# A change to a kernel

A Trainium2 kernel in raw Bass. Each change is traced through the code before it is run; then its result is given, and at the end why.

## The inputs

From the reference program:

~~~python
kernel_name = 'mk_vit_tower_cls_d1_tok_img1024_r4_bb9454'
~~~

The reference program's inputs, by name, type and shape:

~~~text
x: float32 [32, 3, 256, 256]
cls_tok: float32 [1, 1, 256]
L0_tok_scharr: float32 [2, 1, 3, 3]
L0_attn_w_qkv: float32 [256, 768]
L0_attn_b_qkv: float32 [768]
L0_attn_w_out: float32 [256, 256]
L0_attn_b_out: float32 [256]
L0_ffn_clip_x: float32 [1]
L0_ffn_clip_down: float32 [1]
L0_ffn_w_gate: float32 [704, 256]
L0_ffn_w_up: float32 [704, 256]
L0_ffn_w_down: float32 [256, 704]
~~~

## The kernel

This version passes the check below. Parts that the changes do not touch are left out, as marked.

~~~python
import concourse.bass as bass
from concourse import mybir
from contextlib import ExitStack
import numpy as np
B, CH, IMG, D = 32, 3, 256, 256
T = IMG + 1
H, HD = 16, 16
I = 704
P = 128
QT = IMG // P
KC = D // P
KT = 3
KW = P
# ... lines 14 to 20 left out
NS = len(Q_SLOT)
SR = NS * HD
S1, S0 = 0, T
SD = S0 + 1 - (S1 + P + 1)
GB, GR = 8, IMG // 8
GK = GR + 2
GRAY = (0.2989, 0.587, 0.114)
EPS = 1e-5
NEG = -1e30
QMAX = 127.0
MAGIC = 1.5 * 2.0 ** 23
IT = (I + P - 1) // P
IW = [min(P, I - P * k) for k in range(IT)]
TB = 512
NB = B * IMG // TB
C_ID, C_SEL = 0, P
C_MS = C_SEL + 2 * P
C_BAND = C_MS + P
C_END = C_BAND + 3 * GR
def gst_row(dx, i):
    return GR * dx + i if i < GR else 3 * GR + 2 * dx + i - GR
def shape_constants():
# ... lines 43 to 50 left out
    for dy in range(3):
        for dx in range(3):
            for r in range(GR):
                c[gst_row(dx, r + dy), C_BAND + GR * dy + r] = 1.0
    return c
def head_at(i):
    return 8 * (i % 2) + i // 2
def vit_tower(nc, x, cls_tok, scharr, w_qkv, b_qkv, w_out, b_out, clip_x, clip_down,
# ... lines 59 to 65 stand in the diff
            return ctx.enter_context(nc.sbuf_tensor(name, shape, dt))
        def sem(name):
            return ctx.enter_context(nc.semaphore(name))
        h2 = sb("h2", [P, B * QT, D])
        mean2 = sb("mean2", [P, B * QT])
        rstd2 = sb("rstd2", [P, B * QT])
        colmax = sb("colmax", [P, B * QT + 1])
        tab = sb("tab", [P, P])
        ident = tab[:, C_ID:C_ID + P]
        ident_b = sb("ident_b", [P, P], bf16)
        half = sb("half", [P, QT])
        one = sb("one", [P, P])
        crow = sb("crow", [1, D])
        cstat = sb("cstat", [1, 6 + 2])
        wgT, wuT = sb("wgT", [P, KC, I], bf16), sb("wuT", [P, KC, I], bf16)
        wdT = sb("wdT", [P, IT, D], bf16)
        wsc = [sb("wg_sc", [P, IT]), sb("wu_sc", [P, IT]), sb("wd_sc", [P, KC])]
        winv = [sb("wg_inv", [P, IT]), sb("wu_inv", [P, IT]), sb("wd_inv", [P, KC])]
        sd_row = sb("sd_row", [P, D])
# ... lines 85 to 98 stand in the diff
        kpart = sb("kpart", [P, 3, KC, T], bf16)
        qpart = sb("qpart", [P, 3, KC, IMG], bf16)
        mask_s = sb("mask_s", [P, QT, P], bf16)
        wqkv = sb("wqkv", [P, KC, 3 * D])
        wop = sb("wop", [P, KC, D])
        bo_row = sb("bo_row", [P, D])
        bqk = sb("bqk", [P, 6])
        bq4 = sb("bq4", [P, KC])
        bv_row = sb("bv_row", [P, D])
        taps = sb("taps", [3 * GK, 2, 3])
        cw = sb("cw", [3 * GK, 2, GR])
# ... lines 110 to 115 left out
        habs = sb("habs", [P, QT, 2, IMG])
# ... lines 117 to 130 left out
        x2 = sb("x2", [P, QT, D])
        wo = x2
        cls_row, cls_hat = xhat[0:1, 0, :], xhat[0:1, 1, :]
# ... lines 134 to 136 left out
        kst = [sb(f"kst{i}", [SR + 2, H, T], bf16) for i in range(2)]
        qst = [sb(f"qst{i}", [SR + 2, H, IMG], bf16) for i in range(2)]
        vaug = [sb(f"vaug{i}", [P, KT, H, 32]) for i in range(2)]
# ... lines 140 to 144 left out
        early = yun[:, 0, 0:C_END - C_MS]
        yn = sb("yn", [P, KC, IMG])
        den = sb("den", [P, H * IMG // P])
        rec = sb("rec", [H, IMG])
        sel = sb("sel", [P, 2 * P])
        def pb(name, shape):
            return attention.enter_context(nc.psum_tensor(name, shape, fp32))
        SX = pb("SX", [P, 2, 512])
# ... lines 153 to 160 stand in the diff
        s_bq4 = sem("s_bq4")
        s_cst = sem("s_cst")
        s_crs = sem("s_crs")
# ... lines 164 to 167 left out
        gray_step = sem("gray_step")
        gray_saved = sem("gray_saved")
        gst_loaded = sem("gst_loaded")
# ... lines 171 to 189 left out
        max_done = sem("max_done")
# ... lines 191 to 195 left out
        exp_done = sem("exp_done")
# ... lines 197 to 209 left out
        def wait(eng, s, b, per, k):
            if isinstance(b, int):
                if 0 <= b < B:
                    eng.wait_ge(s, b * per + k)
            else:
                eng.wait_ge(s, b * per + k)
# ... lines 216 to 222 left out
        LAST = 6
# ... lines 224 to 231 left out
                step(n, n % 2)
        def rows2(b):
# ... lines 234 to 240 stand in the diff
        w_pe, w_copied = sem("w_pe"), sem("w_copied")
        TW = [(w, k) for w in range(2) for k in range(IT)] + [(2, k) for k in range(KC)]
        def w_ready(w, k):
# ... lines 244 to 307 stand in the diff
                    sp.dma_start(qst[par][SR:SR + 2, 8 * half_:8 * half_ + 8, :], mpart[half_][:, :]
                                 ).then_inc(m_loaded[half_], 16)
            def step(n, par):
                bW, bC, bP, bS, bT, bO = n - 1, n - 2, n - 3, n - 4, n - 5, n - 6
                odd = 1 - par
                max_rows(bT, odd, 1)
                if valid(bO):
                    wait(sp, den_moved, bO, 64, 64)
                    for j in range(4):
                        sp.dma_start(yun[32 * j + HD:32 * j + 2 * HD, 0:4:2, :], yun[32 * j:32 * j + HD, 1:4:2, :]
                                     ).then_inc(y_moved, 16)
                    wait(sp, rec_done, bO, 1, 1)
                    wait(sp, rec_spread, bO - 1, 1, 1)
# ... lines 321 to 339 stand in the diff
                if valid(bS):
                    wait(sp, v_last, bS, 1, 1)
                    wait(sp, pv_done, bT - 1, 4, 4)
                    sp.dma_start(vaug[par][KW - 1:KW, KT - 1, :, 0:HD], vlast[:, :].rearrange("p (h d) -> p h d", d=HD)
                                 ).then_inc(v_placed[par], 16)
                if valid(bP):
                    wait(sp, sT_done, bT, 8, 8)
                    wait(sp, k_low, bP, 1, 1)
                    for s, i in enumerate(K_SLOT):
                        sp.dma_start(kst[odd][s:SR:NS, :, :], kpart[:, i, :, :]).then_inc(kst_loaded[odd], 16)
                if valid(bP):
                    wait(sp, q_low, bP, 1, 1)
                    for s, i in enumerate(Q_SLOT):
                        sp.dma_start(qst[odd][s:SR:NS, :, :], qpart[:, i, :, :]).then_inc(qst_loaded[odd], 16)
                if valid(bT):
                    wait(sp, yun_ready, bT, 2, 2)
# ... lines 356 to 361 stand in the diff
            count = [0]
            def fill(dst, value):
                nc.gpsimd.memset(dst, value).then_inc(s_init, 1)
                count[0] += 1
                pool.wait_ge(s_init, count[0])
            fill(yn[:, :, :], 0.0)
            fill(half[:, :], -0.5)
            fill(minus[:, :], -1.0)
            fill(one[:, :], 1.0)
# ... lines 371 to 385 stand in the diff
                    wait(pool, exp_done, b, 8, 2 * g + 2)
                    nc.gpsimd.tensor_tensor(tick[:, g, :], half[:, :], half[:, :], ALU.add).then_inc(ticked, 1)
# ... lines 388 to 390 left out
            def step(n, par):
                bC, bP, bS, bT, bO = n - 2, n - 3, n - 4, n - 5, n - 6
                select(bT, 1)
                if valid(bS):
                    wait(pool, v_first, bS, 2, 1)
                    row = vcls[:, :].rearrange("p (h d) -> p h d", d=HD)
                    unit = one[0:1, 0:HD].rearrange("p (o d) -> p o d", o=1).broadcast_to([1, H, HD])
                    nc.gpsimd.tensor_tensor(vaug[par][0:1, 0, :, 0:HD], row, unit, ALU.mult).then_inc(v_ready, 1)
# ... lines 399 to 412 left out
                if valid(bC):
                    wait(pool, ln1, bC, LN, LN)
                    wait(pool, xhat_done, bC - 1, 2, 2)
                    nc.gpsimd.tensor_tensor(rs1[:, :], ve1[:, :], half[:, :], ALU.pow).then_inc(rs1_step, 1)
                    nc.gpsimd.tensor_tensor(nmean[:, :], ag1[:, :, 0], minus[:, :], ALU.mult).then_inc(rs1_step, 1)
                    wait(pool, rs1_step, bC, 2, 2)
                    nc.gpsimd.tensor_tensor(nb1[:, :], nmean[:, :], rs1[:, :], ALU.mult).then_inc(rs1_done, 1)
# ... lines 420 to 430 left out
                if valid(n):
                    wait(pool, gray_scaled, n, 3, 3)
                    wait(pool, gray_saved, n - 1, 32, 32)
                    src = lambda c: xin[par][:, c, :, :]
# ... lines 435 to 447 stand in the diff
                    act.wait_ge(w_pe, i + 1)
                    if w < 2:
                        dst = (wgT, wuT)[w][:, :, P * k:P * k + IW[k]]
                        src = SX[:, i % 2, 0:2 * P].rearrange("p (c i) -> p c i", c=KC)[:, :, 0:IW[k]]
                        nc.scalar.activation(dst, src, ACT.Copy, bias=-MAGIC).then_inc(w_copied, 1)
                    else:
                        src = (SX, ST)[k]
                        nc.scalar.activation(wdT[:, 0:4, P * k:P * k + P],
                                             src[:, 0, :].rearrange("p (i o) -> p i o", o=P), ACT.Copy, bias=-MAGIC)
                        nc.scalar.activation(wdT[:, 4, P * k:P * k + P], src[:, 1, 0:P], ACT.Copy, bias=-MAGIC)
                        nc.scalar.activation(wdT[0:IW[-1], 5, P * k:P * k + P], src[0:IW[-1], 1, P:2 * P],
# ... lines 459 to 464 stand in the diff
                        wait(act, sT_done, b, 8, u + 1)
                        if u % 2 == 0:
# ... lines 467 to 470 left out
                        nc.scalar.activation(prob[:, g % 2, 2 * (u % 2):2 * (u % 2) + 2, 0:QEND],
                                             ST[:, :, 0:QEND], ACT.Exp).then_inc(exp_done, 1)
# ... lines 473 to 519 left out
                unnormalised(0)
                exponential(bT, 7)
# ... lines 522 to 527 stand in the diff
                    wait(act, xT_done, bC - 1, 1, 1)
                    for t in range(QT):
# ... lines 530 to 533 left out
                if valid(bC):
                    wait(act, xT_done, bC, 1, 1)
# ... lines 536 to 539 left out
                exponential(bS, 2)
                if valid(n):
# ... lines 542 to 559 stand in the diff
                    last = nc.vector.tensor_copy(
# ... lines 561 to 579 stand in the diff
            dve.wait_ge(s_cst, 2)
            nc.vector.tensor_scalar(cstat[:, 7:8], cstat[:, 7:8], EPS, None, ALU.add).then_inc(s_cst, 1)
            dve.wait_ge(s_crs, 1)
            nc.vector.tensor_scalar(cls_hat, cls_row, cstat[:, 6:7], cstat[:, 7:8],
# ... lines 584 to 589 stand in the diff
            nc.vector.tensor_tensor(vcls[:, :], G[0:1, 1, D:2 * D], bv_row[0:1, :], ALU.add).then_inc(s_kcls, 1)
            dve.wait_ge(s_kcls, 2)
            nc.vector.tensor_copy(kpart[:, 0, :, 0], kcls[:, 0, :]).then_inc(s_kcls, 1)
            dve.wait_ge(s_kcls, 3)
            nc.vector.tensor_tensor(kcls[:, 1, :], kcls[:, 0, :], kpart[:, 0, :, 0], ALU.subtract).then_inc(s_kcls, 1)
# ... lines 595 to 597 left out
            nc.vector.tensor_tensor(kpart[:, 2, :, 0], kcls[:, 1, :], kpart[:, 1, :, 0], ALU.subtract
                                    ).then_inc(s_prep, 1)
            dve.wait_ge(s_cpe, 3)
            nc.vector.tensor_tensor(crow[:, :], G[0:1, 1, 0:D], bo_row[0:1, :], ALU.add).then_inc(s_cst, 1)
# ... lines 602 to 619 stand in the diff
                    if u == 0:
                        wait(dve, mT_done, b - 1, 2, 2)
                    at = slice(2 * (u % 4), 2 * (u % 4) + 2)
                    nc.vector.tensor_reduce(mneg[:, 0, u // 4, 0, at], SX[:, :, S0:S0 + P + 1], AX.X, ALU.max,
                                            negate=True)
                    nc.vector.tensor_reduce(mneg[:, 1, u // 4, 0, at], SX[:, :, S1:S1 + T], AX.X, ALU.max,
                                            negate=True).then_inc(max_done, 1)
                    if u % 4 == 3:
                        m = mneg[:, :, u // 4, 0, :]
                        wait(dve, max_done, b, 8, u + 1)
# ... lines 630 to 633 left out
            def split(b, half_):
                if valid(b):
                    wait(dve, mT_done, b, 2, half_ + 1)
                    wait(dve, m_loaded[half_], b - 1, 16, 16)
                    nc.vector.tensor_copy(mpart[half_][:, :], M[1][0:H, 0:IMG]).then_inc(msplit, 1)
# ... lines 639 to 649 left out
            def edge_stats(b):
                if valid(b):
# ... lines 652 to 654 left out
                    for t in range(QT):
                        nc.vector.bn_aggr(ag1[:, t, :], st1[:, t, :]).then_inc(ln1, 1)
                    wait(dve, ln1, b, LN, 6)
                    nc.vector.tensor_scalar(ve1[:, :], ag1[:, :, 1], EPS, None, ALU.add).then_inc(ln1, 1)
            def edge_kept(b):
                if valid(b):
                    wait(dve, ln1, b, LN, 3)
                    nc.vector.tensor_tensor(h2[:, rows2(b), :], edge[:, :, :], bo2, ALU.add).then_inc(edge_saved, 1)
            def resid_stats(b):
                if valid(b):
# ... lines 665 to 670 left out
                    nc.vector.tensor_reduce(passed[:, 1:2], half[:, :], AX.X, ALU.max)
                    for t in range(QT):
                        nc.vector.bn_aggr(ag2[:, t, :], st2[:, t, :]).then_inc(ln2, 1)
# ... lines 674 to 704 stand in the diff
                split(bT, 1)
                maxima(bS, 0)
                if valid(bO):
                    wait(dve, den_moved, bO, 64, 64)
                    nc.vector.reciprocal(den[:, :], den[:, :]).then_inc(rec_done, 1)
# ... lines 710 to 712 left out
                if valid(bO):
# ... lines 714 to 716 left out
                    nc.vector.tensor_tensor(yn[:, :, :], yun[:, 0:4:2, :],
                                            G[:, 1, :].rearrange("p (c t) -> p c t", c=KC), ALU.mult
                                            ).then_inc(yn_done, 1)
                maxima(bS, 3)
                edge_tile(bC, 1)
                split(bS, 0)
# ... lines 723 to 728 stand in the diff
                    nc.vector.tensor_tensor(h2[:, rows2(bO), :], h2[:, rows2(bO), :],
                                            M[0][:, :].rearrange("p (t d) -> p t d", t=QT), ALU.add
# ... lines 731 to 733 left out
                if valid(bP):
# ... lines 735 to 738 left out
                    nc.vector.tensor_tensor(vlast[:, :], M[1][0:1, 0:D], bv_row[0:1, :], ALU.add).then_inc(v_last, 1)
# ... lines 740 to 745 left out
                if valid(bO):
                    wait(dve, rs2_done, bO, 1, 1)
                    for t in range(QT):
                        nc.vector.tensor_scalar(x2[:, t, :], h2[:, row_of(bO, t), :].rearrange("p o d -> p (o d)"),
                                                ag2[:, t, 0:1], rstd2[:, row_of(bO, t)],
                                                ALU.subtract, ALU.mult).then_inc(x2_step, 1)
                    wait(dve, x2_step, bO, XS, 2)
# ... lines 753 to 777 stand in the diff
                last = mm(G[:, 0, c:c + 1], cls_hat[:, P * c:P * c + P], one[0:1, 0:1], start=True, stop=True)
            last.then_inc(s_cpe, 1)
            pe.wait_ge(s_cst, 5)
# ... lines 781 to 788 left out
            for c in range(KC):
                last = mm(G[0:1, 1, D:2 * D], xT[:, c, 0:1], wqkv[:, c, 2 * D:3 * D], start=c == 0, stop=c == KC - 1)
            last.then_inc(s_cpe, 1)
            pe.wait_ge(s_cst, 6)
            pe.wait_ge(s_kcls, 2)
# ... lines 794 to 801 stand in the diff
                    pe.wait_ge(w_step, w_ready(w, k))
                    if i >= 2:
                        pe.wait_ge(w_copied, i - 1)
                    if w < 2:
                        for c in range(KC):
                            last = nc.tensor.transpose(SX[:, i % 2, P * c:P * c + IW[k]],
                                                       wraw[w][0:IW[k], k, P * c:P * c + P], ident[0:IW[k], 0:IW[k]])
                    else:
                        if k == 0:
                            pe.wait_ge(w_copied, i)
                        for j in range(IT):
                            last = nc.tensor.transpose((SX, ST)[k][0:IW[j], j // 4, P * (j % 4):P * (j % 4) + P],
                                                       wraw[w][:, k, P * j:P * j + IW[j]], ident)
                    last.then_inc(w_pe, 1)
            def step(n, par):
                bC, bP, bS, bT, bO = n - 2, n - 3, n - 4, n - 5, n - 6
                odd = 1 - par
                ends = isinstance(n, int)
# ... lines 820 to 952 left out
                def transposes():
                    if valid(bC):
                        wait(pe, xhat_done, bC, 2, 2)
# ... lines 956 to 958 left out
                        for c in range(KC):
                            for t in range(QT):
                                last = nc.tensor.transpose(M[0][:, IMG * c + P * t:IMG * c + P * t + P],
# ... lines 962 to 969 stand in the diff
                keys(0)
                scores(1)
                scores_t(bT, odd, 4)
                outputs(bT, odd, 1)
# ... lines 974 to 988 left out
                scores(5)
                scores_t(bS, par, 0)
# ... lines 991 to 1009 stand in the diff
        def sb(name, shape, dt=fp32):
            return ctx.enter_context(nc.sbuf_tensor(name, shape, dt))
        h_dram = nc.dram_tensor("h_dram", [NB, P, IT, TB], fp32, kind="Internal").ap()
# ... lines 1013 to 1020 left out
        NC = B
# ... lines 1022 to 1045 left out
        C_CLS, C_CLSQ, C_CLSH, C_PMAX = 11, 13, 14, 15
# ... lines 1047 to 1143 left out
        def _(pool):
# ... lines 1145 to 1149 left out
            def quantise(n, par):
                if on(n):
                    waitb(pool, xq_t, n - 2, 1, 1)
                    if n == 0:
                        pool.wait_ge(c_step, C_COEF)
                    for t in range(2, TT):
                        i = tile_of(n, t, 1)
                        nc.gpsimd.tensor_scalar(xi[par][:, t, :], h2f[:, tile_of(n, t, D)], rstd2[:, i], nbias[:, i],
                                                ALU.mult, ALU.add).then_inc(xquant, 1)
                    waitb(pool, xquant, n, 3, 2)
                    waitb(pool, xnorm_act, n, 2, 2)
                    nc.gpsimd.tensor_scalar(xb[par][:, :, :], xi[par][:, :, :], 1.0, 0.0,
                                            ALU.mult, ALU.add).then_inc(xquant, 1)
# ... lines 1163 to 1235 left out
        def _(dve):
            done = [0]
            def go(ins, at=None):
                ins.then_inc(c_step, 1)
                done[0] += 1
                assert at is None or at == done[0]
                dve.wait_ge(c_step, done[0])
# ... lines 1243 to 1271 left out
            def class_largest():
                nc.vector.tensor_reduce(pmax[0:IW[-1], NB, IT - 1:IT], hbc[0:IW[-1], IT - 1, :], AX.X, ALU.max,
                                        apply_absolute_value=True)
                go(nc.vector.tensor_reduce(pmax[:, NB, 0:IT - 1], hbc[:, 0:IT - 1, :], AX.X, ALU.max,
                                           apply_absolute_value=True), C_PMAX)
            def first(n, par):
                b = n - 2
                if on(b):
                    h = h_of(b, par)
                    def largest(k):
# ... lines 1282 to 1284 left out
                        last = nc.vector.tensor_reduce(pmax[:, b:b + 1, k:k + 1], h[:, k:k + 1, :], AX.X, ALU.max,
                                                       apply_absolute_value=True)
# ... lines 1287 to 1449 left out
~~~

## The check

Each version is built for the chip and then run in the instruction-level simulator with its race detector on. The run must end, and the outputs must be finite and agree with the reference within bounds. A version can fail by a data race, a semaphore race, a deadlock, NaN or inf, wrong values, a read of memory that it has not written, or a refusal by the build. The simulator fills memory that was never written with NaN and refuses most reads of bytes that still belong to an earlier tile.

## Change 1, to the kernel above

~~~diff
--- before.py
+++ after.py
@@ -59,7 +59,7 @@
               w_gate, w_up, w_down, table, out):
     fp32, bf16 = mybir.dt.float32, mybir.dt.bfloat16
     ALU, ACT, AX = mybir.AluOpType, mybir.ActivationFunctionType, mybir.AxisListType
-    gray_dram = nc.dram_tensor("gray_dram", [IMG + 2, IMG + 2], fp32, kind="Internal").ap()
+    gray_dram = [nc.dram_tensor(f"gray_dram{i}", [IMG + 2, IMG + 2], fp32, kind="Internal").ap() for i in range(2)]
     ctx = ExitStack()
     with ctx:
         def sb(name, shape, dt=fp32):
@@ -85,14 +85,13 @@
         clip = sb("clip", [P, 2])
         sg = sb("sg", [P, 2])
         LATE = 40
-        wraw = [h2[:, LATE:LATE + IT, :], h2[:, LATE + IT:LATE + 2 * IT, :],
-                h2[:, LATE + 2 * IT:LATE + 3 * IT, :].rearrange("p n d -> p (n d)")[:, 0:KC * I]
-                .rearrange("p (k i) -> p k i", k=KC)]
-        sdiag = h2[:, LATE + 3 * IT, :].rearrange("p (k q) -> p k q", k=KC)
         attention = ctx.enter_context(ExitStack())
         def sb(name, shape, dt=fp32):
             return attention.enter_context(nc.sbuf_tensor(name, shape, dt))
         xin = [sb(f"xin{i}", [P, CH, QT, IMG]) for i in range(2)]
+        wraw = [h2[:, LATE:LATE + IT, :], h2[:, LATE + IT:LATE + 2 * IT, :],
+                xin[0][:, :, :, :].rearrange("p c t w -> p (c t w)")[:, 0:KC * I].rearrange("p (k i) -> p k i", k=KC)]
+        sdiag = xin[1][:, 0, 0, :].rearrange("p (k q) -> p k q", k=KC)
         kqr = sb("kqr", [P, 3 * KC * T])
         kx, kr = [kqr[:, KC * T * i:KC * T * (i + 1)].rearrange("p (c t) -> p c t", c=KC) for i in range(2)]
         qx = kqr[:, 2 * KC * T:2 * KC * T + KC * IMG].rearrange("p (c t) -> p c t", c=KC)
@@ -153,8 +152,8 @@
         ST = pb("ST", [P, 2, 512])
         G = pb("G", [P, 2, 512])
         M = [pb(f"M{i}", [P, 512]) for i in range(2)]
-        s_const = sem("s_const")
-        s_wo = sem("s_wo")
+        s_tab, s_taps, s_qkv, s_bias = sem("s_tab"), sem("s_taps"), sem("s_qkv"), sem("s_bias")
+        s_late = sem("s_late")
         s_zero = sem("s_zero")
         s_init = sem("s_init")
         s_prep = sem("s_prep")
@@ -234,7 +233,8 @@
             return slice(2 * b, 2 * b + 2) if isinstance(b, int) else bass.ds(b * 2, 2)
         def row_of(b, t):
             return slice(2 * b + t, 2 * b + t + 1) if isinstance(b, int) else bass.ds(b * 2 + t, 1)
-        w_loaded = sem("w_loaded")
+        w_loaded = [sem(f"w_loaded{i}") for i in range(3)]
+        clip_loaded = sem("clip_loaded")
         sig_act = sem("sig_act")
         w_sd = sem("w_sd")
         w_step = sem("w_step")
@@ -244,64 +244,56 @@
             return w * (1 + 2 * 2 + 2 * IT) + (1 + 2 * 2 if w < 2 else 1 + 2) + 2 * (k + 1)
         W_READY = w_ready(2, KC - 1) + KC
         W_ALL = W_READY + 3
-        N_CONST, N_WO, N_INIT = 26, 10, 7 + 2 * (2 + KT - 1)
+        N_BIAS, N_LATE, N_FIRST, N_INIT = 9, 11, 4, 7 + 2 * (2 + KT - 1)
+        NW0, NW2 = 3, B + LAST - 2
         block = attention.enter_context(nc.Block())
         @block.sync
         def _(sp):
-            def const(dst, src, slow=False):
-                sp.dma_start(dst, src, allow_slow_non_contiguous=slow).then_inc(s_const, 16)
-            const(tab[:, :], table[:, 0:P])
-            const(sel[:, :], table[:, C_SEL:C_MS])
-            const(early, table[:, C_MS:C_END])
-            wqk_raw = habs[:, :, :, :].rearrange("p t f w -> p t (f w)")
-            const(wqk_raw, w_qkv.rearrange("(c p) n -> p c n", p=P)[:, :, 0:2 * D])
-            const(wqkv[:, :, 2 * D:], w_qkv.rearrange("(c p) n -> p c n", p=P)[:, :, 2 * D:])
-            const(wo[:, :, :], w_out.rearrange("(c p) n -> p c n", p=P))
-            for c in range(2 * KC):
-                const(bqk[:, c:c + 1], b_qkv[P * c:P * c + P].rearrange("(h d) -> d h", d=HD), slow=True)
-            const(bqk[:, 2 * KC:], b_qkv[2 * D:].rearrange("(c p) -> p c", p=P), slow=True)
-            const(bv_row[:, :], b_qkv[2 * D:3 * D].rearrange("(o n) -> o n", o=1).broadcast_to([P, D]))
-            for dx in range(3):
-                for f in range(2):
-                    tap = scharr[f, 0, :, dx].rearrange("(o n) -> o n", o=1)
-                    const(taps[GR * dx:GR * dx + GR, f, :], tap.broadcast_to([GR, 3]), slow=True)
-                    const(taps[3 * GR + 2 * dx:3 * GR + 2 * dx + 2, f, :], tap.broadcast_to([2, 3]), slow=True)
-            const(bo_row[:, :], b_out.rearrange("(o n) -> o n", o=1).broadcast_to([P, D]))
-            const(cls_row, cls_tok[0, :, :])
-            sp.wait_ge(s_init, N_INIT)
-            for j in range(4):
-                for e in range(2):
-                    at = 32 * j + HD * e
-                    sp.dma_start(wop[at:at + HD, :, :],
-                                 w_out.rearrange("(a c e b d) n -> a b e d c n", a=2, c=KC, e=2, b=2)[j % 2, j // 2, e]
-                                 ).then_inc(s_wo, 16)
-            for i in range(2):
-                sp.dma_start(vaug[i][KW - 1:KW, KT - 1, :, HD:HD + 1], one[0:1, 0:H], allow_slow_non_contiguous=True
-                             ).then_inc(s_wo, 16)
-            zero = yn[:, 0, :]
-            sp.dma_start(gray_dram[0:1, 0:IMG], zero[0:1, :]).then_inc(s_zero, 16)
-            sp.dma_start(gray_dram[IMG + 1:IMG + 2, 0:IMG], zero[0:1, :]).then_inc(s_zero, 16)
-            sp.dma_start(gray_dram[0:1, IMG:IMG + 2], zero[0:1, 0:2]).then_inc(s_zero, 16)
-            sp.dma_start(gray_dram[IMG + 1:IMG + 2, IMG:IMG + 2], zero[0:1, 0:2]).then_inc(s_zero, 16)
-            for col in (0, IMG + 1):
-                for t in range(QT):
-                    sp.dma_start(gray_dram[1 + P * t:1 + P * t + P, col:col + 1],
-                                 zero[:, 0:1], allow_slow_non_contiguous=True).then_inc(s_zero, 16)
-            sp.wait_ge(s_zero, 16 * 8)
             xv = x.rearrange("b c (t p) w -> b p c t w", p=P)
             def load_x(b, par):
                 src = xv[b] if isinstance(b, int) else xv[bass.ds(b, 1)].rearrange("o p c t w -> (o p) c t w")
                 for c in range(CH):
                     sp.dma_start(xin[par][:, c, :, :], src[:, c]).then_inc(x_loaded[par], 16)
             load_x(0, 0)
-            for src, dst in ((w_gate, wraw[0]), (w_up, wraw[1])):
-                sp.dma_start(dst[:, 0:IT - 1, :], src[0:P * (IT - 1)].rearrange("(k p) d -> p k d", p=P)
-                             ).then_inc(w_loaded, 16)
-                sp.dma_start(dst[0:IW[-1], IT - 1, :], src[P * (IT - 1):I]).then_inc(w_loaded, 16)
-            sp.dma_start(wraw[2][:, :, :], w_down.rearrange("(k p) i -> p k i", p=P)).then_inc(w_loaded, 16)
-            for i, c in enumerate((clip_x, clip_down)):
-                sp.dma_start(clip[:, i:i + 1], c.rearrange("(o n) -> o n", o=1).broadcast_to([P, 1])
-                             ).then_inc(w_loaded, 16)
+            sp.dma_start(early, table[:, C_MS:C_END]).then_inc(s_tab, 16)
+            sp.dma_start(tab[:, :], table[:, 0:P]).then_inc(s_tab, 16)
+            wqk_raw = habs[:, :, :, :].rearrange("p t f w -> p t (f w)")
+            sp.dma_start(wqk_raw, w_qkv.rearrange("(c p) n -> p c n", p=P)[:, :, 0:2 * D]).then_inc(s_qkv, 16)
+            sp.dma_start(wqkv[:, :, 2 * D:], w_qkv.rearrange("(c p) n -> p c n", p=P)[:, :, 2 * D:]).then_inc(s_qkv, 16)
+            sp.dma_start(bv_row[:, :], b_qkv[2 * D:3 * D].rearrange("(o n) -> o n", o=1).broadcast_to([P, D])
+                         ).then_inc(s_bias, 16)
+            sp.dma_start(bo_row[:, :], b_out.rearrange("(o n) -> o n", o=1).broadcast_to([P, D])).then_inc(s_bias, 16)
+            sp.dma_start(wo[:, :, :], w_out.rearrange("(c p) n -> p c n", p=P)).then_inc(s_bias, 16)
+            sp.wait_ge(s_init, 1)
+            zero = yn[:, :, :].rearrange("p c t -> p (c t)")
+            GP = IMG + 2
+            for g in gray_dram:
+                for at, k in ((0, IMG + 1), (IMG * GP + IMG + 1, IMG + 3)):
+                    sp.dma_start(bass.AP(g.tensor, at, [[GP * GP, 1], [1, k]]), zero[0:1, 0:k]).then_inc(s_zero, 16)
+                sp.dma_start(bass.AP(g.tensor, IMG + 1, [[GP, P], [P * GP, QT], [1, 2]]),
+                             zero[:, 0:2 * QT].rearrange("p (t e) -> p t e", t=QT)).then_inc(s_zero, 16)
+            def load_w(w, src):
+                sp.dma_start(wraw[w][:, 0:IT - 1, :], src[0:P * (IT - 1)].rearrange("(k p) d -> p k d", p=P)
+                             ).then_inc(w_loaded[w], 16)
+                sp.dma_start(wraw[w][0:IW[-1], IT - 1, :], src[P * (IT - 1):I]).then_inc(w_loaded[w], 16)
+            def load_late():
+                sp.wait_ge(s_init, N_INIT)
+                sp.dma_start(sel[:, :], table[:, C_SEL:C_MS]).then_inc(s_late, 16)
+                for j in range(4):
+                    for e in range(2):
+                        at = 32 * j + HD * e
+                        sp.dma_start(wop[at:at + HD, :, :],
+                                     w_out.rearrange("(a c e b d) n -> a b e d c n", a=2, c=KC, e=2, b=2)[j % 2, j // 2, e]
+                                     ).then_inc(s_late, 16)
+                for i in range(2):
+                    sp.dma_start(vaug[i][KW - 1:KW, KT - 1, :, HD:HD + 1], one[0:1, 0:H],
+                                 allow_slow_non_contiguous=True).then_inc(s_late, 16)
+            def load_down():
+                sp.wait_ge(gray_step, 2 * (B - 1))
+                sp.dma_start(wraw[2][:, :, :], w_down.rearrange("(k p) i -> p k i", p=P)).then_inc(w_loaded[2], 16)
+                for i, c in enumerate((clip_x, clip_down)):
+                    sp.dma_start(clip[:, i:i + 1], c.rearrange("(o n) -> o n", o=1).broadcast_to([P, 1])
+                                 ).then_inc(clip_loaded, 16)
             def max_rows(b, par, half_):
                 if valid(b):
                     wait(sp, msplit, b, 2, half_ + 1)
@@ -321,19 +313,23 @@
                     sp.dma_start(rec[:, :], den[:, :]).then_inc(rec_moved, 16)
                 if valid(bW):
                     wait(sp, gray_step, bW, 2, 2)
-                    wait(sp, gst_loaded, bC, 96, 96)
+                    wait(sp, gst_loaded, bC - 1, 96, 96)
                     for t in range(QT):
-                        sp.dma_start(gray_dram[1 + P * t:1 + P * t + P, 1:1 + IMG],
+                        sp.dma_start(gray_dram[odd][1 + P * t:1 + P * t + P, 1:1 + IMG],
                                      gray[:, t, :]).then_inc(gray_saved, 16)
+                if isinstance(n, int) and n == 1:
+                    load_w(0, w_gate)
                 if valid(n + 1):
                     wait(sp, gray_step, bW, 2, 2)
                     load_x(n + 1, odd)
                 if valid(bW):
                     wait(sp, gray_saved, bW, 32, 32)
                     wait(sp, conv_done, bC, 2, 2)
+                    if isinstance(n, int) and n == 1:
+                        sp.wait_ge(s_zero, 16 * 6)
                     for dx in range(3):
                         for row, k, at in ((0, GR, GR * dx), (GR, 2, 3 * GR + 2 * dx)):
-                            src = bass.AP(gray_dram.tensor, dx + row * (IMG + 2),
+                            src = bass.AP(gray_dram[odd].tensor, dx + row * (IMG + 2),
                                           [[IMG + 2, k], [GR * (IMG + 2), GB], [1, IMG]])
                             sp.dma_start(gst[at:at + k, :, :], src).then_inc(gst_loaded, 16)
                 max_rows(bS, par, 0)
@@ -356,6 +352,12 @@
                     for j in range(4):
                         sp.dma_start(den[32 * j:32 * j + 32, :], yun[32 * j + HD:32 * j + HD + 1, :, :]
                                      ).then_inc(den_moved, 16)
+                if isinstance(n, int) and n == 1:
+                    load_w(1, w_up)
+                if isinstance(n, int) and n == 2:
+                    load_late()
+                if isinstance(n, int) and n == B:
+                    load_down()
             pipeline(sp, step)
         @block.gpsimd
         def _(pool):
@@ -371,15 +373,17 @@
             fill(prob[:, :, :, :], 0.0)
             fill(colmax[:, :], 0.0)
             fill(wdT[IW[-1]:P, IT - 1, :], 0.0)
-            for i in range(2):
-                fill(vaug[i][:, :, :, :], 0.0)
-                for k in range(KT - 1):
-                    fill(vaug[i][:, k, :, HD:HD + 1], 1.0)
-                fill(kst[i][SR:SR + 2, :, :], 1.0)
-            pool.wait_ge(s_cst, 3)
-            nc.gpsimd.tensor_tensor(cstat[:, 7:8], cstat[:, 7:8], half[0:1, 0:1], ALU.pow).then_inc(s_crs, 1)
-            pool.wait_ge(s_cst, 11)
-            nc.gpsimd.tensor_tensor(cstat[:, 7:8], cstat[:, 7:8], half[0:1, 0:1], ALU.pow).then_inc(s_crs, 1)
+            def fill_values():
+                for i in range(2):
+                    fill(vaug[i][:, :, :, :], 0.0)
+                    for k in range(KT - 1):
+                        fill(vaug[i][:, k, :, HD:HD + 1], 1.0)
+            def fill_keys():
+                for i in range(2):
+                    fill(kst[i][SR:SR + 2, :, :], 1.0)
+            def class_rstd(i):
+                pool.wait_ge(s_cst, (3, 11)[i])
+                nc.gpsimd.tensor_tensor(cstat[:, 7:8], cstat[:, 7:8], half[0:1, 0:1], ALU.pow).then_inc(s_crs, 1)
             def select(b, g):
                 if valid(b):
                     wait(pool, ticked, b - 1, 4, g + 1)
@@ -435,13 +439,31 @@
                     nc.gpsimd.tensor_tensor(gray[:, :, :], src(0), src(1), ALU.add).then_inc(gray_step, 1)
                     wait(pool, gray_step, n, 2, 1)
                     nc.gpsimd.tensor_tensor(gray[:, :, :], gray[:, :, :], src(2), ALU.add).then_inc(gray_step, 1)
+                if isinstance(n, int) and n == 0:
+                    class_rstd(0)
+                    pool.wait_ge(gray_step, 2)
+                    pool.wait_ge(s_crs, 1)
+                    fill_values()
+                if isinstance(n, int) and n == 1:
+                    pool.wait_ge(gray_step, 4)
+                    fill_keys()
+                if isinstance(n, int) and n == 2:
+                    class_rstd(1)
             pipeline(pool, step)
         @block.scalar
         def _(act):
-            act.wait_ge(s_const, 16 * N_CONST)
-            nc.scalar.mul(bq4[:, :], bqk[:, 0:KC], HD ** -0.5).then_inc(s_bq4, 1)
-            act.wait_ge(s_bq4, 1)
-            act.wait_ge(s_prep, 11)
+            for dx in range(3):
+                tap = scharr[:, 0, :, dx].rearrange("(o f) y -> o f y", o=1)
+                act.dma_start(taps[GR * dx:GR * dx + GR, :, :], tap.broadcast_to([GR, 2, 3]),
+                              allow_slow_non_contiguous=True).then_inc(s_taps, 16)
+                act.dma_start(taps[3 * GR + 2 * dx:3 * GR + 2 * dx + 2, :, :], tap.broadcast_to([2, 2, 3]),
+                              allow_slow_non_contiguous=True).then_inc(s_taps, 16)
+            act.dma_start(cls_row, cls_tok[0, :, :]).then_inc(s_bias, 16)
+            for c in range(2 * KC):
+                act.dma_start(bqk[:, c:c + 1], b_qkv[P * c:P * c + P].rearrange("(h d) -> d h", d=HD),
+                              allow_slow_non_contiguous=True).then_inc(s_bias, 16)
+            act.dma_start(bqk[:, 2 * KC:], b_qkv[2 * D:].rearrange("(c p) -> p c", p=P),
+                          allow_slow_non_contiguous=True).then_inc(s_bias, 16)
             def place_weights(tiles):
                 for i in tiles:
                     w, k = TW[i]
@@ -459,6 +481,12 @@
                                              ACT.Copy, bias=-MAGIC).then_inc(w_copied, 1)
             def step(n, par):
                 bC, bP, bS, bT = n - 2, n - 3, n - 4, n - 5
+                if isinstance(n, int) and n == 2:
+                    act.wait_ge(s_prep, 11)
+                    nc.scalar.mul(bq4[:, :], bqk[:, 0:KC], HD ** -0.5).then_inc(s_bq4, 1)
+                    act.wait_ge(s_bq4, 1)
+                if isinstance(n, int) and n == 4:
+                    act.wait_ge(s_init, N_INIT)
                 def exponential(b, u):
                     if valid(b):
                         g = u // 2
@@ -522,6 +550,8 @@
                 if valid(bP):
                     wait(act, q_rest, bP, 1, 1)
                     nc.scalar.copy(qpart[:, 1, :, :], qr[:, :, :]).then_inc(q_mid, 1)
+                if isinstance(n, int) and n == 3:
+                    place_weights(range(0, IT))
                 exponential(bS, 0)
                 if valid(bC):
                     wait(act, rs1_done, bC, 1, 1)
@@ -542,18 +572,57 @@
                     wait2(act, x_loaded, n, par, 48)
                     for c in range(CH):
                         nc.scalar.mul(xin[par][:, c, :, :], xin[par][:, c, :, :], GRAY[c]).then_inc(gray_scaled, 1)
-                if isinstance(n, int) and n == 1:
-                    act.wait_ge(w_loaded, 16 * 7)
+                if isinstance(n, int) and n == 3:
+                    place_weights(range(IT, 2 * IT))
+                if isinstance(n, int) and n == B + 2:
+                    act.wait_ge(clip_loaded, 16 * 2)
                     nc.scalar.activation(sg[:, :], clip[:, :], ACT.Exp, scale=-1.0).then_inc(sig_act, 1)
-                if isinstance(n, int) and n == 2:
-                    place_weights(range(0, IT))
-                if isinstance(n, int) and n == 3:
-                    place_weights(range(IT, len(TW)))
+                if isinstance(n, int) and n == NW2:
+                    place_weights(range(2 * IT, len(TW)))
             pipeline(act, step)
         @block.vector
         def _(dve):
-            dve.wait_ge(s_const, 16 * N_CONST)
-            dve.wait_ge(s_init, N_INIT)
+            w_steps = [0]
+            def go(ins):
+                ins.then_inc(w_step, 1)
+                w_steps[0] += 1
+                dve.wait_ge(w_step, w_steps[0])
+            def scales(w):
+                dve.wait_ge(w_loaded[w], 32 if w < 2 else 16)
+                n = IT - 1 if w < 2 else KC
+                if w < 2:
+                    nc.vector.tensor_reduce(wsc[w][0:IW[-1], n:n + 1], wraw[w][0:IW[-1], n, :], AX.X, ALU.max,
+                                            apply_absolute_value=True)
+                go(nc.vector.tensor_reduce(wsc[w][:, 0:n], wraw[w][:, 0:n, :], AX.X, ALU.max,
+                                           apply_absolute_value=True))
+                tiles = [(slice(0, P), slice(0, n))] + ([(slice(0, IW[-1]), slice(n, n + 1))] if w < 2 else [])
+                for ps, ks in tiles:
+                    go(nc.vector.tensor_scalar(wsc[w][ps, ks], wsc[w][ps, ks], 1 / QMAX, None, ALU.mult))
+                    go(nc.vector.reciprocal(winv[w][ps, ks], wsc[w][ps, ks]))
+            def quantise(w, tiles):
+                for k in tiles:
+                    r = slice(0, IW[k] if w < 2 else P)
+                    go(nc.vector.tensor_scalar(wraw[w][r, k, :], wraw[w][r, k, :], winv[w][r, k:k + 1],
+                                               MAGIC, ALU.mult, ALU.add))
+                    go(nc.vector.tensor_scalar(wraw[w][r, k, :], wraw[w][r, k, :], MAGIC + QMAX,
+                                               MAGIC - QMAX - 1, ALU.min, ALU.max))
+            dve.wait_ge(s_tab, 16 * 2)
+            dve.wait_ge(s_init, N_FIRST)
+            nc.vector.tensor_copy(ident_b[:, :], ident).then_inc(s_prep, 1)
+            for t in range(QT):
+                nc.vector.tensor_copy(mask_s[:, t, :], early[:, 0:P]).then_inc(s_prep, 1)
+            dve.wait_ge(s_taps, 16 * 6)
+            for f in range(2):
+                for dy in range(3):
+                    band = early[0:3 * GK, P + GR * dy:P + GR * dy + GR]
+                    dve.wait_ge(s_prep, 3 + 3 * f + dy)
+                    if dy == 0:
+                        nc.vector.tensor_scalar(cw[:, f, :], band, taps[:, f, dy:dy + 1], None, ALU.mult
+                                                ).then_inc(s_prep, 1)
+                    else:
+                        nc.vector.scalar_tensor_tensor(cw[:, f, :], band, taps[:, f, dy:dy + 1], cw[:, f, :],
+                                                       ALU.mult, ALU.add).then_inc(s_prep, 1)
+            dve.wait_ge(s_qkv, 16 * 2)
             wqk_raw = habs[:, :, :, :].rearrange("p t f w -> p t (f w)")
             for c in range(KC):
                 for m in range(2 * KC):
@@ -561,19 +630,7 @@
                         wqkv[:, c, P * m:P * m + P].rearrange("p (d h) -> p d h", d=HD),
                         wqk_raw[:, c, P * m:P * m + P].rearrange("p (h d) -> p d h", d=HD))
             last.then_inc(s_prep, 1)
-            nc.vector.tensor_copy(ident_b[:, :], ident).then_inc(s_prep, 1)
-            for t in range(QT):
-                nc.vector.tensor_copy(mask_s[:, t, :], early[:, 0:P]).then_inc(s_prep, 1)
-            for f in range(2):
-                for dy in range(3):
-                    band = early[0:3 * GK, P + GR * dy:P + GR * dy + GR]
-                    dve.wait_ge(s_prep, 4 + 3 * f + dy)
-                    if dy == 0:
-                        nc.vector.tensor_scalar(cw[:, f, :], band, taps[:, f, dy:dy + 1], None, ALU.mult
-                                                ).then_inc(s_prep, 1)
-                    else:
-                        nc.vector.scalar_tensor_tensor(cw[:, f, :], band, taps[:, f, dy:dy + 1], cw[:, f, :],
-                                                       ALU.mult, ALU.add).then_inc(s_prep, 1)
+            dve.wait_ge(s_bias, 16 * N_BIAS)
             nc.vector.bn_stats(cstat[:, 0:6], cls_row).then_inc(s_cst, 1)
             dve.wait_ge(s_cst, 1)
             nc.vector.bn_aggr(cstat[:, 6:8], cstat[:, 0:6]).then_inc(s_cst, 1)
@@ -584,6 +641,8 @@
                                     ALU.subtract, ALU.mult).then_inc(s_cst, 1)
             dve.wait_ge(s_cpe, 1)
             nc.vector.tensor_copy(xT[:, :, 0], G[:, 0, 0:KC]).then_inc(s_cst, 1)
+            scales(0)
+            quantise(0, range(0, NW0))
             dve.wait_ge(s_cpe, 2)
             nc.vector.tensor_tensor(ccol[:, :], G[:, 0, 4:4 + KC], bqk[:, 2 * KC:3 * KC], ALU.add).then_inc(s_cst, 1)
             nc.vector.tensor_tensor(kcls[:, 0, :], G[:, 0, 8:8 + KC], bqk[:, KC:2 * KC], ALU.add).then_inc(s_kcls, 1)
@@ -602,18 +661,20 @@
             dve.wait_ge(s_cst, 7)
             nc.vector.tensor_tensor(crow[:, :], crow[:, :], cls_row, ALU.add).then_inc(s_cst, 1)
             dve.wait_ge(s_cst, 8)
-            nc.vector.bn_stats(cstat[:, 0:6], crow[:, :]).then_inc(s_cst, 1)
-            dve.wait_ge(s_cst, 9)
-            nc.vector.bn_aggr(cstat[:, 6:8], cstat[:, 0:6]).then_inc(s_cst, 1)
-            dve.wait_ge(s_cst, 10)
-            nc.vector.tensor_scalar(cstat[:, 7:8], cstat[:, 7:8], EPS, None, ALU.add).then_inc(s_cst, 1)
-            dve.wait_ge(s_crs, 2)
-            nc.vector.tensor_scalar(cls_hat, crow[:, :], cstat[:, 6:7], cstat[:, 7:8],
-                                    ALU.subtract, ALU.mult).then_inc(s_cst, 1)
-            dve.wait_ge(s_cst, 12)
-            nc.vector.tensor_reduce(colmax[0:1, B * QT:B * QT + 1], cls_hat, AX.X, ALU.max,
-                                    apply_absolute_value=True).then_inc(s_cst, 1)
-            dve.wait_ge(s_cst, 13)
+            def class_stats():
+                nc.vector.bn_stats(cstat[:, 0:6], crow[:, :]).then_inc(s_cst, 1)
+                dve.wait_ge(s_cst, 9)
+                nc.vector.bn_aggr(cstat[:, 6:8], cstat[:, 0:6]).then_inc(s_cst, 1)
+                dve.wait_ge(s_cst, 10)
+                nc.vector.tensor_scalar(cstat[:, 7:8], cstat[:, 7:8], EPS, None, ALU.add).then_inc(s_cst, 1)
+            def class_largest():
+                dve.wait_ge(s_crs, 2)
+                nc.vector.tensor_scalar(x2[0:1, 0, :], crow[:, :], cstat[:, 6:7], cstat[:, 7:8],
+                                        ALU.subtract, ALU.mult).then_inc(s_cst, 1)
+                dve.wait_ge(s_cst, 12)
+                nc.vector.tensor_reduce(colmax[0:1, B * QT:B * QT + 1], x2[0:1, 0, :], AX.X, ALU.max,
+                                        apply_absolute_value=True).then_inc(s_cst, 1)
+                dve.wait_ge(s_cst, 13)
             def maxima(b, u):
                 if valid(b):
                     wait(dve, s_done, b, 8, u + 1)
@@ -674,31 +735,6 @@
                     wait(dve, ln2, b, LN, 5)
                     wait(dve, rs2_done, b - 1, 1, 1)
                     nc.vector.tensor_scalar(ve2[:, :], ag2[:, :, 1], EPS, None, ALU.add).then_inc(ln2, 2)
-            w_steps = [0]
-            def go(ins):
-                ins.then_inc(w_step, 1)
-                w_steps[0] += 1
-                dve.wait_ge(w_step, w_steps[0])
-            def quantise(w):
-                n = IT - 1 if w < 2 else KC
-                if w < 2:
-                    nc.vector.tensor_reduce(wsc[w][0:IW[-1], n:n + 1], wraw[w][0:IW[-1], n, :], AX.X, ALU.max,
-                                            apply_absolute_value=True)
-                go(nc.vector.tensor_reduce(wsc[w][:, 0:n], wraw[w][:, 0:n, :], AX.X, ALU.max,
-                                                   apply_absolute_value=True))
-                tiles = [(slice(0, P), slice(0, n))] + ([(slice(0, IW[-1]), slice(n, n + 1))] if w < 2 else [])
-                for ps, ks in tiles:
-                    go(nc.vector.tensor_scalar(wsc[w][ps, ks], wsc[w][ps, ks], 1 / QMAX, None, ALU.mult))
-                    go(nc.vector.reciprocal(winv[w][ps, ks], wsc[w][ps, ks]))
-                for k in range(n + (w < 2)):
-                    r = slice(0, IW[k] if w < 2 else P)
-                    go(nc.vector.tensor_scalar(wraw[w][r, k, :], wraw[w][r, k, :], winv[w][r, k:k + 1],
-                                                       MAGIC, ALU.mult, ALU.add))
-                    go(nc.vector.tensor_scalar(wraw[w][r, k, :], wraw[w][r, k, :], MAGIC + QMAX,
-                                                       MAGIC - QMAX - 1, ALU.min, ALU.max))
-                if w == 2:
-                    for k in range(KC):
-                        go(nc.vector.tensor_scalar(sdiag[:, k, :], ident, wsc[2][:, k:k + 1], None, ALU.mult))
             def step(n, par):
                 bC, bP, bS, bT, bO = n - 2, n - 3, n - 4, n - 5, n - 6
                 odd = 1 - par
@@ -723,6 +759,13 @@
                 edge_stats(bC)
                 maxima(bS, 4)
                 edge_kept(bC)
+                if isinstance(n, int) and n == 2:
+                    class_stats()
+                    quantise(0, range(NW0, IT))
+                if isinstance(n, int) and n == 3:
+                    dve.wait_ge(s_init, N_INIT)
+                    scales(1)
+                    quantise(1, range(IT))
                 maxima(bS, 5)
                 if valid(bO):
                     wait(dve, out_done, bO, 1, 1)
@@ -753,25 +796,26 @@
                     nc.vector.tensor_reduce(colmax[:, rows2(bO)], x2[:, :, :], AX.X, ALU.max,
                                             apply_absolute_value=True)
                     nc.vector.tensor_reduce(mean2[:, rows2(bO)], ag2[:, :, 0:1], AX.X, ALU.max).then_inc(x2_step, 2)
-                if isinstance(n, int) and n < 3:
-                    if n == 0:
-                        dve.wait_ge(w_loaded, 16 * 7)
-                    quantise(n)
-                    if n == 2:
-                        dve.wait_ge(sig_act, 1)
-                        go(nc.vector.tensor_scalar(sg[:, :], sg[:, :], 1.0, None, ALU.add))
-                        go(nc.vector.reciprocal(sg[:, :], sg[:, :]))
-                        go(nc.vector.tensor_scalar(sg[:, :], sg[:, :], 1 / QMAX, None, ALU.mult))
                 if isinstance(n, int) and n == 3:
+                    class_largest()
+                if isinstance(n, int) and n == NW2:
+                    scales(2)
+                    quantise(2, range(KC))
+                    dve.wait_ge(gray_step, 2 * B)
+                    for k in range(KC):
+                        go(nc.vector.tensor_scalar(sdiag[:, k, :], ident, wsc[2][:, k:k + 1], None, ALU.mult))
+                    dve.wait_ge(sig_act, 1)
+                    go(nc.vector.tensor_scalar(sg[:, :], sg[:, :], 1.0, None, ALU.add))
+                    go(nc.vector.reciprocal(sg[:, :], sg[:, :]))
+                    go(nc.vector.tensor_scalar(sg[:, :], sg[:, :], 1 / QMAX, None, ALU.mult))
+                if isinstance(n, int) and n == B + LAST - 1:
                     dve.wait_ge(w_pe, len(TW) + 1)
-                    nc.vector.tensor_copy(sd_row[:, :], G[:, 1, 0:D]).then_inc(w_sd, 1)
+                    nc.vector.tensor_copy(sd_row[:, :], SX[:, 1, D:2 * D]).then_inc(w_sd, 1)
             pipeline(dve, step)
         @block.tensor
         def _(pe):
             mm = nc.tensor.matmul
-            pe.wait_ge(s_const, 16 * N_CONST)
-            pe.wait_ge(s_wo, 16 * N_WO)
-            pe.wait_ge(s_init, N_INIT)
+            pe.wait_ge(s_init, N_FIRST)
             pe.wait_ge(s_prep, 10)
             pe.wait_ge(s_cst, 4)
             for c in range(KC):
@@ -794,8 +838,6 @@
             for m in range(KC):
                 last = mm(G[0:1, 1, 0:D], ccol[:, m:m + 1], wo[:, m, :], start=m == 0, stop=m == KC - 1)
             last.then_inc(s_cpe, 1)
-            pe.wait_ge(s_cst, 8)
-            pe.wait_ge(s_prep, 11)
             def turn(tiles):
                 for i in tiles:
                     w, k = TW[i]
@@ -962,8 +1004,11 @@
                                                            xhat[:, t, P * c:P * c + P], ident)
                         last.then_inc(xT_done, 1)
                 if ends and n == 4:
-                    pe.wait_ge(w_copied, len(TW))
-                    pe.wait_ge(w_sd, 1)
+                    pe.wait_ge(w_copied, 2 * IT)
+                    pe.wait_ge(s_init, N_INIT)
+                    pe.wait_ge(s_late, 16 * N_LATE)
+                    pe.wait_ge(s_cst, 8)
+                    pe.wait_ge(s_prep, 11)
                 scores(0)
                 scores_t(bT, odd, 3)
                 edges(0)
@@ -991,19 +1036,24 @@
                 outputs(bT, odd, 3)
                 scores(6)
                 scores_t(bS, par, 1)
+                if ends and n == 3:
+                    turn(range(0, IT))
                 values()
                 transposes()
                 scores(7)
                 scores_t(bS, par, 2)
                 outputs(bS, par, 0)
                 turn_max(1)
-                if ends and n == 2:
-                    turn(range(0, IT))
                 if ends and n == 3:
-                    turn(range(IT, len(TW)))
+                    turn(range(IT, 2 * IT))
+                if ends and n == NW2:
+                    pe.wait_ge(max_done, 8 * B)
+                    pe.wait_ge(exp_done, 8 * B)
+                    turn(range(2 * IT, len(TW)))
                     pe.wait_ge(w_step, W_READY)
+                    pe.wait_ge(w_copied, 2 * IT + 1)
                     for k in range(KC):
-                        last = mm(G[:, 1, P * k:P * k + P], one[:, :], sdiag[:, k, :], start=True, stop=True)
+                        last = mm(SX[:, 1, D + P * k:D + P * k + P], one[:, :], sdiag[:, k, :], start=True, stop=True)
                     last.then_inc(w_pe, 1)
             pipeline(pe, step)
         attention.close()
~~~

### Trace

1. Hunks in order.
- `gray_dram` becomes two DRAM tensors.
- `wraw[2]` moves from `h2` to `xin[0]`, `sdiag` to `xin[1][:, 0, 0, :]`.
- `s_const`, `s_wo` give way to `s_tab`, `s_taps`, `s_qkv`, `s_bias`, `s_late`.
- `w_loaded` becomes three semaphores, plus `clip_loaded`.
- New constants `N_BIAS` 9, `N_LATE` 11, `N_FIRST` 4, `NW0` 3, `NW2` 36. SP prologue reordered; new zero DMAs; `load_w`, `load_late`, `load_down`.
- SP step: `gst_loaded` wait on `bC - 1`, `gray_dram[odd]`, `s_zero` wait at n=1; late loads at n=1, 2, 32.
- Pool: `vaug`, `kst` fills and `class_rstd` move to steps 0 to 2.
- ACT: issues `taps`, `cls_row`, `bqk` DMAs; `bq4` at n=2; `place_weights` at n=3 and 36; `sg` at 34.
- DVE: prologue waits split; `scales`/`quantise` spread out; `class_stats` n=2; `class_largest` n=3 writes `x2[0:1, 0, :]`; `sd_row` read from `SX`.
- PE: prologue waits reduced, some moved to n=4; `turn` at n=3 and 36; `sdiag` matmul into `SX[:, 1, D:2D]`.

2. Counts. `s_tab` 2 DMAs, `s_taps` 6, `s_qkv` 2. `s_bias`: 3 on SP, 1+4+1 on ACT, 9. `s_late`: 1+8+2=11. `s_zero`: 3 per tensor, 6. `s_init`: `N_INIT` = 7+8 = 15; prologue fills `yn`, `half`, `minus`, `one`, `prob`, `colmax`, `wdT` = 7, `fill_values` 6, `fill_keys` 2, total 15. Every DMA wait asks for the full total. `fill` waits after each memset, so `s_init` 1 means `yn` and 4 means `one`.

3. Zero borders, `GP`=258. Run (0, 257) covers row 0, columns 0 to 256. The pair DMA writes 257 + r·258 and the next element for r=0..255: column 257 of row r, column 0 of row r+1. The last run starts at 256·258+257 = 66305 with 259 elements and ends at 66564 = 258². Border complete, no element twice, interior untouched. Source `yn` has 512 columns and follows `s_init` ≥ 1. `gst` loads at n=1 follow `sp.wait_ge(s_zero, 16 * 6)`, which also precedes any later write of `yn`.

4. `gray_dram` reuse. Image bW uses parity 1 - n%2; the previous user is bW-2 = `bC - 1`, and the wait is for (bW-2)·96+96. Can image bW-1's increments meet that wait? At n=3 the wait is 96. Step 2 issued image 1's `gst` loads after `wait(sp, conv_done, bC, 2, 2)` for image 0, whose convolution consumes all of image 0's loads. So 96 was reached before image 1's DMAs were issued; this rests on PE's `gst_loaded` wait, which is left out.

5. `s_prep`. DVE order is now `ident_b` 1, masks 2 and 3, `cw` 4 to 9 with waits 3+3f+dy, `wqkv` 10, `kpart` 11. PE's `s_prep` 10 therefore covers `wqkv`. PE's `s_cst` 4 follows DVE's `s_bias` and `s_tab` waits, so `wo`, `cls_row`, `ident` have landed. `habs` is `wqk_raw` until `s_prep` 10; the convolution that refills it comes later on PE.

6. `s_cst` and `s_crs`. Prologue DVE: 1, 2, 3, wait `s_crs` 1. Pool gives it at the end of step 0 after the gray adds, which need ACT's `gray_scaled` for image 0. ACT has no prologue wait now and needs only `x_loaded`. No cycle. `scales(0)` waits `w_loaded[0]` 32, issued at SP n=1 after `gray_step` 2. That too is free of DVE. `class_stats` at n=2 gives 9 to 11; pool n=2 waits 11, after `nb1` for image 0, and `edge_stats(bC)` precedes `class_stats`. ACT n=2 waits `s_prep` 11, reached in DVE's prologue.

7. Removed PE wait `s_cst` 8 after the prologue. It protected DVE's read of `G[0:1, 1, 0:D]` into `crow` (after `s_cpe` 3). The next PE write into bank `G[:, 1]` decides. The bodies of `edges`, `keys`, `values` are left out. Anything depending on `xhat_done` of image 0 follows DVE step 2's statistics, hence `dve.wait_ge(s_cst, 8)`. A convolution at n=2 writing `G` would depend on such a wait or race; its bank is not printed.

8. `xhat` holds `cls_row` and `cls_hat`. ACT writes `xhat` at n=2 after `rs1_done`, which follows `ln1` from DVE step 2, after `s_cst` 8 retired the last `cls_row` read. PE's `cls_hat` read finished at `s_cpe` 1. The second normalisation now goes to `x2[0:1, 0, :]`, aliasing `wo`, last read by the matmul that gives `s_cpe` 3, awaited by DVE. `x2` is next written at n=6, after `s_cst` 13. `colmax` memset (fill 6) precedes `class_largest` through `s_init` 15 at n=3.

9. Late fills. `load_late` waits `N_INIT` before writing `vaug` row 127. Pool's `vaug` write at n=4 follows its fills. SP's `vlast` DMA at n=4 follows `load_late`'s wait, and touches columns 0:16 against column 16. `kst` fills cover rows `SR:SR+2`, loads `s:SR:NS`. PE n=4 waits `s_init` and `s_late`. ACT waits `s_init` at n=4 for `prob`.

10. `w_step`. Weight 0: 5 + 12 = 17, weight 1 to 34, weight 2: 3 + 4 = 41 = `w_ready(2, 1)`; `W_READY` 43, `W_ALL` 46. The emitted order matches. At n=3, PE's first `turn` needs at most 17, given at DVE n=2. The second needs 34 from DVE n=3, after `edge_kept`; PE's `values`, `transposes` stand before it, and DVE's block needs only `s_init` and `w_loaded[1]`. ACT's first `place_weights` sits after the `qpart` copy, which needs PE's `keys` and queries, printed or placed before `turn`; `xhat` for image 1 comes after it, and `transposes` after `turn`. No cycle seen. `SX` is free at n=3 as bS=-1; `w_copied` 12 guards `scores(0)` at n=4.

11. Tail, images: `xin[0]` last holds image 30, `xin[1]` image 31. `load_down` waits `gray_step` 62 = end of image 30's adds; ACT's scaling precedes them. `sdiag` waits 64. 1408 ≤ 1536 columns. At n=36 bS=32 is invalid, bT=31. PE waits `max_done` and `exp_done` 256, freeing `SX` and `ST`. The `isinstance` tests need n=32, 34, 36, 37 to be ints; `pipeline` is left out.

12. Tail, PSUM. Tile 12 writes `SX[:, 0]` and `SX[:, 1, 0:256]`, tile 13 writes `ST`. The `sdiag` matmuls into `SX[:, 1, 256:512]` share that bank, and `w_copied` 13 orders them after ACT's tile-12 copies. ACT's tile 13 reads `ST` only. Two `start=True` groups have disjoint columns and no accumulation. DVE reads at n=37 after `w_pe` 15. Cycle check: PE's `turn` needs DVE's `quantise` of weight 2 in step 36, which stands behind DVE's waits for `out_done` and `rs2_done` for image 30 from earlier work. ACT's `place_weights` ends its step 36.

13. Removed wait `w_sd`: `sd_row` is read in the later block, left out. `wraw[0..1]` use `h2` rows 40 to 51, written by images 20 onward, long after n=3.

14. Forecast. No printed line shows a certain fault; counts agree. The riskiest new access is the `sdiag` matmul into `SX[:, 1]`, closed by `pe.wait_ge(w_copied, 2 * IT + 1)`. The open point is PE's early bank use after losing `s_cst` 8, a possible race. A pass is expected.

Verdict before the run: it passes the check (chance of passing: 62 in 100).

### Result

The version passed the check. It also gave the right result on a Trainium2 chip.

## Why change 1 passed

A near version failed with a data race:

~~~text
PsumBankConflict: PSUM bank conflict (core 0): PE WRITE(SX) and the earlier Activation READ(SX) both use PSUM bank 1, partitions 0-31, and nothing orders them: the earlier instruction is Activation instruction #957 and engine PE is only synchronized with Activation instructions through #953.
Prior Instruction I-2396 : ACT Activation out=[dt.bfloat16@wdT_set+1280:[[1536, 64], [1, 128]]] in=[dt.float32@SX_set+640:[[1024, 64], [1, 128]], -12582912, 1, 0] func=ActivationFunctionType.Copy  update:S[w_copied]++1
[cut]
~~~

From that version to this one:

~~~diff
--- before.py
+++ after.py
@@ -1052,4 +1052,5 @@
                     turn(range(2 * IT, len(TW)))
                     pe.wait_ge(w_step, W_READY)
+                    pe.wait_ge(w_copied, 2 * IT + 1)
                     for k in range(KC):
                         last = mm(SX[:, 1, D + P * k:D + P * k + P], one[:, :], sdiag[:, k, :], start=True, stop=True)
~~~

The riskiest place is the tail at n == `NW2` (36), where the `sdiag` matmuls moved from `G[:, 1]` to `SX[:, 1, D + P * k:D + P * k + P]`, columns 256 to 511 of bank 1. Tile 12 (w=2, k=0) also uses that bank: transposes j=4 and j=5 write into `SX[:, 1, 0:256]` (j=5 on 64 partitions only), and ACT copies them into `wdT`. The columns are disjoint, but the Trainium skill, "PSUM — Partial Sum Buffer", states that two engines collide on one bank and quadrant even at different addresses.

`pe.wait_ge(w_copied, 2 * IT + 1)` waits for 13, the increment carried by tile 12's last copy. The near version lacks that line, so PE's latest `w_copied` waits ask for at most 12. Its message names I-2396, which reads `SX_set+640` (512 + 128, so `src[0:IW[-1], 1, P:2 * P]`, 64 partitions), writes `wdT_set+1280` (tile 5) and raises `w_copied`. The PE write is cut from the message; tile 13 writes `ST`, so PE's next write to `SX` after tile 12's transposes is the first `sdiag` matmul, which stands directly behind the added wait. On a chip such an overlap could corrupt `wdT` (not run).

In the kernel before the change these matmuls wrote `G[:, 1]`, a bank that `place_weights` does not read, so no wait was needed.

The trace in hindsight. Step 12 decided it: it saw the shared bank `SX[:, 1]` and closed it with `w_copied` 13, the line the near version lacks. Steps 4 (PE's `gst_loaded` wait), 7 (banks used by `edges`, `keys`, `values`), 11 (`pipeline` giving ints at 32, 34, 36, 37) and 13 (the later read of `sd_row`) rested on left-out lines; step 10 placed the query matmuls before `turn` without seeing them. The pass settles these for the check: dropping PE's prologue wait on `s_cst` 8 produced no reported race on `G[:, 1]`, and no wait cycle formed at n=3 or n=36.

To carry over. When a matmul output is moved into unused columns of a PSUM tensor, list every other engine's access to that 2 KiB bank and find the wait that covers the last such read; disjoint columns do not separate them.
